# A change to a kernel

A Trainium2 kernel in raw Bass. Each change is traced through the code before it is run; then its result is given, and at the end why.

## The inputs

From the reference program:

~~~python
kernel_name = 'mk_decoder_postln_d2_seqx_r8_d1acb9'
~~~

The reference program's inputs, by name, type and shape:

~~~text
x: float32 [16, 128, 256]
ctx_2048: float32 [16, 128, 256]
L0_attn_W_in: float32 [256, 1156]
L0_attn_conv_w: float32 [640, 4]
L0_attn_conv_b: float32 [640]
L0_attn_dt_bias: float32 [4]
L0_attn_A_log: float32 [4]
L0_attn_D: float32 [4]
L0_attn_norm_w: float32 [512]
L0_attn_W_out: float32 [512, 256]
L0_xattn_Wq: float32 [512, 256]
L0_xattn_Wk: float32 [256, 64]
L0_xattn_Wv: float32 [256, 64]
L0_xattn_Wsk: float32 [256, 64]
L0_xattn_Wsv: float32 [256, 64]
L0_xattn_Wo: float32 [256, 256]
L0_ffn_weight: float8_e4m3fn [256, 256]
L0_ffn_weight_scale: float32 []
L0_ffn_input_scale: bfloat16 []
L1_attn_W_Q: float32 [16, 128, 256]
L1_attn_W_K: float32 [16, 128, 256]
L1_attn_W_V: float32 [16, 128, 256]
L1_attn_W_O: float32 [16, 256, 128]
L1_xattn_time_decay: float32 [256]
L1_xattn_time_first: float32 [256]
L1_ffn_w1: float32 [1024, 256]
L1_ffn_g1: float32 [256]
L1_ffn_w2: float32 [1024, 256]
L1_ffn_g2: float32 [256]
L1_ffn_w3: float32 [256, 1024]
L1_ffn_g3: float32 [1024]
~~~

## The kernel

This version passes the check below. Parts that the changes do not touch are left out, as marked.

~~~python
from contextlib import ExitStack
import concourse.bass as bass
from concourse import mybir
F32 = mybir.dt.float32
BF16 = mybir.dt.bfloat16
I32 = mybir.dt.int32
U8 = mybir.dt.uint8
FP8 = mybir.dt.float8e4
ACT = mybir.ActivationFunctionType
ALU = mybir.AluOpType
AX_X = mybir.AxisListType.X
B, T, D = 16, 128, 256
# ... lines 13 to 18 left out
AH, AE = 16, 128
FF = 1024
KF = FF // 128
MASKED = -1e30
ROUND = 1.5 * 2.0 ** 23
ATANH_HALF = 0.5493061443340549
LN_EPS, SSM_EPS, RMS_EPS = 1e-5, 1e-5, 1e-8
class Step:
    def __init__(self, t, parity, peeled):
        self.t, self.parity, self.peeled = t, parity, peeled
    def due(self, lag):
        if self.peeled:
            return [(self.t - lag, (self.t - lag) % 2)] if 0 <= self.t - lag < B else []
        return [(self.t - lag, (self.parity - lag) % 2)]
def pipeline(eng, step, depth):
# ... lines 34 to 36 left out
    with eng.Fori(head // 2, B // 2) as pair:
# ... lines 38 to 40 left out
    for t in range(B, B + depth):
        step(Step(t, t % 2, True))
def need(eng, sem, value):
    if isinstance(value, int) and value <= 0:
        return
    eng.wait_ge(sem, value)
def decoder(nc, a):
# ... lines 48 to 53 left out
    with ctx:
# ... lines 55 to 59 left out
        x_res = sb("x_res", [128, B, D])
# ... lines 61 to 91 left out
        wkvd = sb("wkvd", [128, KD, 2])
        dec = sb("dec", [128, KD])
        eu = sb("eu", [128, KD])
        g12 = sb("g12", [128, 2, D])
        g3 = sb("g3", [128, FF])
        wt1 = sb("wt1", [128, KD, FF], BF16)
        wt2 = sb("wt2", [128, KD, FF], BF16)
        wt3 = sb("wt3", [128, KF, D], BF16)
        tern = sb("tern", [128, 3, 8])
        cf = sb("cf", [128, 3])
        big = sb("big", [128, 4 * AH * AE * KD])
        wqk_a = big[:, 0:2 * KD * AH * AE].rearrange("p (w k n) -> p w k n", w=2, k=KD)
        wv_a = big[:, 2 * KD * AH * AE:3 * KD * AH * AE].rearrange("p (k n) -> p k n", k=KD)
        wo_a = big[:, 3 * KD * AH * AE:].rearrange("p (h n) -> p h n", h=AH)
        raw = [big[:, n * 2048:(n + 1) * 2048] for n in range(3)]
        tmp_lt = big[:, 3 * 2048:4 * 2048]
        w8t = tmp_lt[:, 0:KD * D]
        w8m = tmp_lt[:, KD * D:KD * D + KD * D // 4].bitcast(U8)
        work = sb("work", [128, 13312])
        room = [0]
        def take(shape, dt=F32):
# ... lines 113 to 118 left out
            assert room[0] <= 13312, room[0]
# ... lines 120 to 134 left out
        s_big = sem("s_big")
        s_out = sem("s_out")
        PREP_STEPS = 21
        ln_names = ["mamba", "cross", "fp8", "causal", "wkv", "ffn"]
        ln_sum = {n: sem(f"ln_sum_{n}") for n in ln_names}
        ln_rstd = {n: sem(f"ln_rstd_{n}") for n in ln_names}
        ln_done = {n: sem(f"ln_done_{n}") for n in ln_names}
# ... lines 142 to 149 left out
        def ln_power(pool, ph, i, p, kept=2):
            need(pool, ln_sum[ph], 3 * i + 3)
            need(pool, ln_done[ph], i + 1 - kept)
            settle(pool)
            nc.gpsimd.tensor_scalar(rstd[:, p, 0:1], mv[:, p, 1:2], LN_EPS, 1.0, ALU.add, ALU.mult)\
# ... lines 155 to 158 left out
        def ln_apply(dve, ph, i, p):
            need(dve, ln_rstd[ph], 2 * i + 2)
            nc.vector.tensor_scalar(x_res[:, i, :] if isinstance(i, int) else x_res[:, bass.ds(i, 1), :],
                                    res[:, p, :] if isinstance(i, int) else res[:, p:p + 1, :],
                                    mv[:, p, 0:1], rstd[:, p, 1:2],
                                    ALU.subtract, ALU.mult).then_inc(ln_done[ph], 1)
# ... lines 165 to 175 left out
        dts = take([4, B, NH])
        dt = take([B, NH])
        a_dt = take([B, NH])
# ... lines 179 to 188 left out
        xT_all = big[:, 8192:8192 + B * D].rearrange("p (i k t) -> p i k t", i=B, k=KD)
# ... lines 190 to 211 left out
        def mamba_sync(sp):
            def step(st):
# ... lines 214 to 217 left out
                if st.peeled and st.t == 1:
# ... lines 219 to 223 left out
        def mamba_tensor(pe):
            def step(st):
# ... lines 226 to 231 left out
                for i, p in st.due(2):
                    if st.peeled and st.t == 2:
# ... lines 234 to 240 left out
                    need(pe, ln_sum["mamba"], 3 * i - 5)
# ... lines 242 to 260 left out
                if st.peeled and st.t == 1:
                    need(pe, m_all, 16)
                    for s in range(B):
# ... lines 264 to 268 left out
                for i, p in st.due(3):
                    if st.peeled and st.t == 3:
                        need(pe, s_wout, 4)
                    need(pe, m_yte, i + 1)
                    need(pe, ln_sum["mamba"], 3 * i - 2)
                    need(pe, m_mix, 5 * i + 6 if not isinstance(i, int) else min(5 * i + 6, 5 * B))
# ... lines 275 to 288 left out
        def mamba_scalar(act):
            def step(st):
# ... lines 291 to 314 left out
                if st.peeled and st.t == 1:
                    r = bank[5][:, 0:B * NH].rearrange("p (i h) -> p i h", i=B)
# ... lines 317 to 333 left out
        def mamba_gpsimd(pool):
            def step(st):
                if st.peeled and st.t == 1:
                    need(pool, m_sp, 4)
                    nc.gpsimd.tensor_tensor(dt, dts[:, 1, :, :], dts[:, 3, :, :], ALU.add).then_inc(m_dt, 1)
                    need(pool, m_dt, 1)
                    nc.gpsimd.tensor_tensor(a_dt, dt, neg_a[:, :].unsqueeze(1).to_broadcast([128, B, NH]), ALU.mult).then_inc(m_dt, 1)
# ... lines 341 to 347 left out
                for i, p in st.due(2):
                    need(pool, m_sq, i + 1)
                    need(pool, ln_sum["mamba"], 3 * i - 5)
                    settle(pool)
                    nc.gpsimd.tensor_scalar(ms[:, p, 1:2], ms[:, p, 0:1], 1.0 / DI, SSM_EPS, ALU.mult, ALU.add).then_inc(m_rs, 1)
                    need(pool, m_rs, 2 * i + 1)
                    nc.gpsimd.tensor_tensor(ms[:, p, 2:3], ms[:, p, 1:2], half[:, 0:1], ALU.pow).then_inc(m_rs, 1)
                for i, p in st.due(3):
                    ln_power(pool, "mamba", i, p)
            pipeline(pool, step, 3)
        def mamba_vector(dve):
            def step(st):
# ... lines 360 to 371 left out
                for i, p in st.due(1):
                    need(dve, m_ev, 9 * i + 7)
                    for k in range(3):
                        for c in range(NCH):
                            if k > 0:
                                need(dve, m_conv, 15 * i + NCH * (k - 1) + c + 1)
                            nc.vector.scalar_tensor_tensor(cv[:, p, c, :], pad[:, p, c, 1 + k:1 + k + T], conv_w[:, c, k:k + 1],
                                                           cv[:, p, c, :], ALU.mult, ALU.add).then_inc(m_conv, 1)
                    need(dve, m_ev, 9 * i + 9)
                    need(dve, m_yg, i - 1)
                    nc.vector.scalar_tensor_tensor(zg[:, p, :], ez[:, p, :], 1.0, zc[:, p, :], ALU.add, ALU.mult).then_inc(m_zg, 1)
                for i, p in st.due(3):
                    need(dve, m_o, i + 1)
                    need(dve, m_rs, 2 * i + 2)
                    need(dve, ln_done["mamba"], i - 1)
                    nc.vector.scalar_tensor_tensor(res[:, p:p + 1, :], bank[6][:, 256:512].unsqueeze(1), ms[:, p, 2:3], row(x_res, i),
                                                   ALU.mult, ALU.add).then_inc(ln_sum["mamba"], 1)
                    ln_stats(dve, "mamba", i, p)
# ... lines 390 to 395 left out
                for i, p in st.due(1):
                    need(dve, m_th, i + 1)
                    need(dve, m_c, 3 * i - 3)
                    nc.vector.scalar_tensor_tensor(bcT[0:64, p, 0, :], ev[0:64, p, 4, :], 1.0, cv[0:64, p, 4, :], ALU.add, ALU.mult)\
                        .then_inc(m_silu, 1)
                    nc.vector.scalar_tensor_tensor(bcT[0:64, p, 1, :], ev[64:128, p, 4, :], 1.0, cv[64:128, p, 4, :], ALU.add, ALU.mult)\
                        .then_inc(m_silu, 1)
                    nc.vector.scalar_tensor_tensor(u[:, p, :, :], ev[:, p, 0:4, :], 1.0, cv[:, p, 0:4, :], ALU.add, ALU.mult)\
                        .then_inc(m_silu, 1)
                for i, p in st.due(4):
                    ln_apply(dve, "mamba", i, p)
                if st.peeled and st.t == 2:
# ... lines 408 to 459 left out
        def cross_sync(sp):
            sp.wait_ge(ln_done["mamba"], B)
# ... lines 462 to 469 left out
        def cross_tensor(pe):
            pe.wait_ge(ln_done["mamba"], B)
# ... lines 472 to 484 left out
            def scores_t(live, unit):
                s, c, j = unit // 4, unit // 2 % 2, 2 * (unit % 2)
                for i, p in live:
                    need(pe, c_ex, 16 * i + 2 * unit - 2)
                    if unit == 1:
                        need(pe, c_kte, upto(2 * i + 4, 2 * B))
# ... lines 491 to 501 left out
            def weighted_values(live, s):
                for i, p in live:
                    need(pe, c_ex, 16 * i + 8 * s + 8)
                    need(pe, c_ve, upto(i + 2, B))
# ... lines 506 to 511 left out
            def outputs_transposed(live, s):
                for i, p in live:
                    if s == 0:
                        need(pe, c_pve, 2 * i + 2)
                        need(pe, c_mte, upto(2 * i + 3, 2 * B))
# ... lines 517 to 522 left out
            def step(st):
                new, first, second, third = st.due(0), st.due(1), st.due(2), st.due(3)
# ... lines 525 to 552 left out
                for i, p in new:
# ... lines 554 to 563 left out
                for i, p in new:
# ... lines 565 to 575 left out
                outputs_transposed(third, 1)
                scores_t(second, 4)
                scores(first, 4)
                for i, p in first:
                    need(pe, c_pe, upto(2 * i + 4, 2 * B))
                    for s in range(2):
                        for k in range(KD):
                            last = nc.tensor.matmul(bank[6][:, 64 * s:64 * s + 64], xcT[:, p, 2 * s + k, :], wkv_x[:, s, k, 64:128],
                                                    start=k == 0, stop=k == 1)
                    last.then_inc(c_v, 1)
                scores_t(second, 5)
                scores(first, 5)
                weighted_values(second, 0)
                for i, p in third:
                    need(pe, c_on, 4 * i + 4)
                    for k in range(KD):
                        last = nc.tensor.transpose(bank[7][:, k * T:(k + 1) * T], on[:, k * 128:(k + 1) * 128], ident[:, :])
                    last.then_inc(c_nt, 1)
                scores_t(second, 6)
                scores(first, 6)
                for i, p in third:
                    need(pe, c_nte, i + 1)
                    for k in range(KD):
                        last = nc.tensor.matmul(bank[7][:, 0:D], onT[:, k, :], wo_x[:, k, :], start=k == 0, stop=k == 1)
                    last.then_inc(c_wo, 1)
# ... lines 601 to 606 stand in the diff
            def weights(live, unit):
                s, c, j = unit // 4, unit // 2 % 2, 2 * (unit % 2)
                for i, p in live:
                    if unit % 4 == 0:
                        need(act, c_pv, 2 * i - 1 + s)
                    need(act, c_st, 8 * i + unit + 1)
                    for b in range(2):
                        nc.scalar.activation(pT[s][:, c, :, j + b, :], bank[2 + j + b][:, :].rearrange("p (g t) -> p g t", g=4), ACT.Exp)\
# ... lines 615 to 624 stand in the diff
                        need(act, c_mt, 2 * i + n + 1)
                        nc.scalar.copy(qmT[:, 8 * n:8 * n + 8, :], bankb[7 - n].rearrange("p (h t) -> p h t", h=8)).then_inc(c_mte, 1)
                weights(second, 0)
                for i, p in new:
                    need(act, c_xt, i + 1)
                    need(act, c_v, i - 1)
                    nc.scalar.copy(xcT[:, p, KD:2 * KD, :], bank[6][:, 0:D].rearrange("p (k t) -> p k t", k=KD)).then_inc(c_xte, 1)
                weights(second, 1)
                weights(second, 2)
                for i, p in new:
                    need(act, c_pj, i + 1)
                    need(act, c_sp, 10 * i)
                    nc.scalar.activation(q_f, bank[6][:, 0:D], ACT.Copy, scale=float(XD) ** -0.5).then_inc(c_pe, 1)
                    nc.scalar.copy(k_f, bank[6][:, D:D + 128].rearrange("p (s g d) -> p s g d", s=2, g=XG)).then_inc(c_pe, 1)
                weights(second, 3)
                weights(second, 4)
                for i, p in first:
                    need(act, c_v, i + 1)
                    need(act, c_pv, 2 * i - 2)
                    nc.scalar.copy(v_tok[:, p, :, :, 0:XD], bank[6][:, 0:128].rearrange("p (s g d) -> p s g d", s=2, g=XG)).then_inc(c_ve, 1)
                weights(second, 5)
                weights(second, 6)
                for i, p in third:
                    need(act, c_nt, i + 1)
# ... lines 649 to 654 stand in the diff
            def step(st):
                for i, p in st.due(0):
                    need(pool, c_xt, i - 1)
                    need(pool, ln_done["mamba"], i + 1)
                    settle(pool)
                    nc.gpsimd.tensor_copy(xs_c[:, p:p + 1, :], row(x_res, i)).then_inc(c_xs, 1)
                    q_h = q_f.rearrange("p (h d) -> p h d", d=XD)
                    q_rh = q_r.rearrange("p (h d) -> p h d", d=XD)
                    need(pool, c_pe, 2 * i + 1)
                    need(pool, c_mt, 2 * i - 2)
                    settle(pool)
                    nc.gpsimd.tensor_copy(q_tok[:, p, :, 0:3 * XD].rearrange("p h (n d) -> p h n d", d=XD),
                                          q_h.unsqueeze(2).to_broadcast([128, XH, 3, XD])).then_inc(c_sp, 1)
                    need(pool, c_sp, 10 * i + 1)
                    settle(pool)
                    nc.gpsimd.tensor_tensor(q_rh, q_h, q_tok[:, p, :, 0:XD], ALU.subtract).then_inc(c_sp, 1)
                    need(pool, c_sp, 10 * i + 2)
                    settle(pool)
                    nc.gpsimd.tensor_copy(q_tok[:, p, :, 3 * XD:5 * XD].rearrange("p h (n d) -> p h n d", d=XD),
                                          q_rh.unsqueeze(2).to_broadcast([128, XH, 2, XD])).then_inc(c_sp, 1)
                    need(pool, c_sp, 10 * i + 3)
                    settle(pool)
                    nc.gpsimd.tensor_tensor(q_tok[:, p, :, 5 * XD:6 * XD], q_rh, q_tok[:, p, :, 3 * XD:4 * XD], ALU.subtract).then_inc(c_sp, 1)
                    k_h = k_f.rearrange("p s g d -> p (s g) d")
                    k_rh = k_r.rearrange("p s g d -> p (s g) d")
                    k_t = k_tok[:, :, :, 0, :].rearrange("p s g n -> p (s g) n")
                    k_u = k_tok[:, :, :, 1, :].rearrange("p s g n -> p (s g) n")
                    need(pool, c_pe, 2 * i + 2)
                    need(pool, c_kt, 2 * i)
                    settle(pool)
                    nc.gpsimd.tensor_copy(k_t[:, :, 0:XD], k_h).then_inc(c_sp, 1)
                    nc.gpsimd.tensor_copy(k_t[:, :, 3 * XD:7 * XD].rearrange("p g (n d) -> p g n d", d=2 * XD)[:, :, :, 0:XD],
                                          k_h.unsqueeze(2).to_broadcast([128, 2 * XG, 2, XD])).then_inc(c_sp, 1)
                    need(pool, c_sp, 10 * i + 6)
                    settle(pool)
                    nc.gpsimd.tensor_tensor(k_rh, k_h, k_t[:, :, 0:XD], ALU.subtract).then_inc(c_sp, 1)
                    need(pool, c_sp, 10 * i + 7)
                    settle(pool)
                    nc.gpsimd.tensor_copy(k_t[:, :, XD:7 * XD].rearrange("p g (n d) -> p g n d", d=3 * XD)[:, :, :, 0:XD],
                                          k_rh.unsqueeze(2).to_broadcast([128, 2 * XG, 2, XD])).then_inc(c_sp, 1)
                    need(pool, c_sp, 10 * i + 8)
                    settle(pool)
                    nc.gpsimd.tensor_tensor(k_t[:, :, 2 * XD:3 * XD], k_rh, k_t[:, :, XD:2 * XD], ALU.subtract).then_inc(c_sp, 1)
                    need(pool, c_sp, 10 * i + 9)
                    settle(pool)
                    nc.gpsimd.tensor_copy(k_u[:, :, 0:6 * XD], k_t[:, :, 0:6 * XD]).then_inc(c_sp, 1)
# ... lines 701 to 706 stand in the diff
                n, j = unit // 2, 2 * (unit % 2)
                for i, p in live:
                    need(dve, c_s, 8 * i + unit + 1)
                    for b in range(2):
                        nc.vector.tensor_reduce(mx[:, p, 2 * n:2 * n + 2, j + b], bank[b][:, :].rearrange("p (g k) -> p g k", g=2),
                                                AX_X, ALU.max).then_inc(c_mx, 1)
            def own_terms(live, s):
                half_h = slice(16 * s, 16 * s + 16)
                for i, p in live:
                    need(dve, c_mx, 16 * i + 8 * s + 8)
                    need(dve, c_qt, 2 * i + 2)
                    mx_h = mx[:, p, 4 * s:4 * s + 4, :].rearrange("p g j -> p (g j)")
                    part = [q_tok[:, p, half_h, OWN_TERM + n] for n in range(3)]
                    nc.vector.tensor_tensor(own[:, 0, half_h], neg_pos[:, half_h], mx_h, ALU.subtract).then_inc(c_qmm, 1)
                    nc.vector.tensor_tensor(part[0], neg_pos[:, half_h], mx_h, ALU.subtract).then_inc(c_qmm, 1)
                    need(dve, c_qmm, 10 * i + 5 * s + 2)
                    nc.vector.tensor_tensor(own[:, 1, half_h], own[:, 0, half_h], part[0], ALU.subtract).then_inc(c_qmm, 1)
                    nc.vector.tensor_tensor(part[1], own[:, 0, half_h], part[0], ALU.subtract).then_inc(c_qmm, 1)
                    need(dve, c_qmm, 10 * i + 5 * s + 4)
                    nc.vector.tensor_tensor(part[2], own[:, 1, half_h], part[1], ALU.subtract).then_inc(c_qmm, 1)
            def over_sums(live, s):
                for i, p in live:
                    o = bank[7][:, :].rearrange("p (j g d) -> p j g d", j=XR, d=32)
                    need(dve, c_ot, 2 * i + s + 1)
                    need(dve, c_nt, i)
                    nc.vector.reciprocal(rc[:, s, :, :].unsqueeze(3), o[:, :, :, XD:XD + 1]).then_inc(c_on, 1)
# ... lines 733 to 741 left out
            def step(st):
# ... lines 743 to 748 left out
                    need(dve, c_s, 8 * i)
                    for n in range(2):
                        need(dve, c_qt, 2 * i + n + 1)
                        nc.vector.tensor_copy(qT[:, 8 * n:8 * n + 8, :], bankb[n].rearrange("p (h t) -> p h t", h=8)).then_inc(c_qte, 1)
                for i, p in second:
                    need(dve, c_mt, 2 * i + 2)
                    nc.vector.tensor_copy(q_tok[:, p, :, OWN_TERM:QR], own_pos[:, :, :]).then_inc(c_own, 1)
                maxima(first, 0)
                for i, p in st.due(4):
                    ln_apply(dve, "cross", i, p)
                maxima(first, 1)
                over_sums(third, 0)
                maxima(first, 2)
                maxima(first, 3)
                own_terms(first, 0)
                over_sums(third, 1)
                maxima(first, 4)
                maxima(first, 5)
                values_out(second, 0)
                maxima(first, 6)
                for i, p in third:
                    need(dve, c_wo, i + 1)
                    need(dve, ln_done["cross"], i - 1)
                    nc.vector.tensor_tensor(res[:, p:p + 1, :], bank[7][:, 0:D].unsqueeze(1), row(x_res, i), ALU.add)\
                        .then_inc(ln_sum["cross"], 1)
                    ln_stats(dve, "cross", i, p)
# ... lines 775 to 780 stand in the diff
        f_e = take([D])
        f_s = take([D])
        f_q = take([D], BF16)
        f_qT = take([KD, T], BF16)
        GR, GW = 4, 4 * AE
        a_x = take([2, D])
        a_xT = take([2, KD, T])
        a_q = take([AH, T])
        a_k = take([AH, T])
        a_v = take([AH, AE])
        a_p = take([2, 4, T])
        a_pT = take([2, 4, T])
        a_z = take([AH, T])
        a_m = take([2, 4])
        a_sum = take([2, 4])
        a_r = take([2, 4])
        SEG = T + 1
        w_x = take([1, D])
        w_yT = take([KD, T])
        free_in = w_in[:, :, :].rearrange("p a b -> p (a b)")
        free_out = w_out[:, :, :].rearrange("p a b -> p (a b)")
        W4 = 2 * KD * SEG
        w_in4 = free_in[:, 0:W4].rearrange("p (a k s) -> p a k s", a=2, k=KD)
        w_sum = free_in[:, W4:2 * W4].rearrange("p (a k s) -> p a k s", a=2, k=KD)
        w_dec = free_in[:, 2 * W4:3 * W4].rearrange("p (a k s) -> p a k s", a=2, k=KD)
# ... lines 806 to 843 left out
        def middle_tensor(pe):
            pe.wait_ge(ln_done["cross"], B)
            bank7b = bank[7][:, :].bitcast(BF16)
            def step(st):
                lin, proj, attn, wkv = st.due(0), st.due(1), st.due(2), st.due(3)
                if st.peeled and st.t == 1:
                    pe.wait_ge(s_big, 64)
# ... lines 851 to 857 left out
                for n in range(GR + 3):
# ... lines 859 to 867 left out
                    for i, p in proj if n < GR else []:
# ... lines 869 to 872 left out
                        for w in range(2):
                            for j in range(4):
                                h = 4 * n + j
                                for k in range(KD):
                                    last = nc.tensor.matmul(bank[1 + w][:, j * T:(j + 1) * T], wqk_a[:, w, k, h * AE:(h + 1) * AE],
# ... lines 878 to 894 left out
                    for i, p in proj if 2 <= n <= GR + 1 else []:
                        need(pe, a_ve, 4 * i + n - 2)
                        for k in range(KD):
                            last = nc.tensor.matmul(bank[3][:, :], a_xT[:, p, k, :], wv_a[:, k, (n - 2) * GW:(n - 1) * GW],
# ... lines 899 to 920 left out
                    for i, p in wkv if n == 3 else []:
                        need(pe, w_xs, i + 1)
                        need(pe, ln_sum["fp8"], upto(3 * i + 10, 3 * B))
                        need(pe, a_xte, upto(i + 3, B))
# ... lines 925 to 934 left out
        def middle_scalar(act):
            act.wait_ge(ln_done["cross"], B)
            bank7b = bank[7][:, :].bitcast(BF16)
            def step(st):
                lin, proj, attn, wkv = st.due(0), st.due(1), st.due(2), st.due(3)
                if st.peeled and st.t == 2:
# ... lines 941 to 975 left out
        def middle_gpsimd(pool):
            pool.wait_ge(ln_done["cross"], B)
            nc.gpsimd.memset(w_in4.rearrange("p a k s -> p (a k) s")[:, :, 0:1], 0.0).then_inc(w_set, 1)
            nc.gpsimd.memset(w_dec.rearrange("p a k s -> p (a k) s")[:, :, 0:1], 0.0).then_inc(w_set, 1)
            def step(st):
# ... lines 981 to 983 left out
                for n in range(GR):
# ... lines 985 to 988 left out
                    for i, p in wkv if n == 1 else []:
                        need(pool, w_xt, i)
                        need(pool, ln_done["causal"], i + 1)
# ... lines 992 to 995 left out
                for i, p in lin:
                    need(pool, a_xt, i - 1)
                    need(pool, ln_done["fp8"], i + 1)
# ... lines 999 to 1003 left out
        def middle_vector(dve):
            dve.wait_ge(ln_done["cross"], B)
# ... lines 1006 to 1009 left out
            def quantise(i):
# ... lines 1011 to 1020 left out
                nc.vector.tensor_tensor(f_s, f_c[:, 0, :], f_e, ALU.add).then_inc(f_quant, 1)
                need(dve, f_quant, 6 * i + 5)
                nc.vector.tensor_tensor(f_q, f_s, f_e, ALU.subtract).then_inc(f_quant, 1)
            def recurrence(i, p):
# ... lines 1025 to 1029 left out
                nc.vector.tensor_tensor_scan(w_sum.rearrange("p a b c -> p (a b c)"), w_dec.rearrange("p a b c -> p (a b c)"),
                                             w_in4.rearrange("p a b c -> p (a b c)"), 0.0, ALU.mult, ALU.add).then_inc(w_kv, 1)
                need(dve, w_kv, 6 * i + 2)
                for k in range(KD):
                    nc.vector.scalar_tensor_tensor(w_nd[:, :, k, :], w_in4[:, :, k, 1:SEG], eu[:, k:k + 1], w_sum[:, :, k, 0:T],
                                                   ALU.mult, ALU.add).then_inc(w_kv, 1)
                need(dve, w_kv, 6 * i + 4)
                nc.vector.reciprocal(w_nd[:, 1, :, :], w_nd[:, 1, :, :]).then_inc(w_kv, 1)
# ... lines 1038 to 1040 left out
            def step(st):
                lin, proj, attn, wkv = st.due(0), st.due(1), st.due(2), st.due(3)
                for i, p in wkv:
                    need(dve, a_o, i + 1)
                    need(dve, ln_done["causal"], i)
                    nc.vector.tensor_tensor(res[:, LNC:LNC + 1, :], bank[6][:, 0:D].unsqueeze(1), row(x_res, i), ALU.add)\
                        .then_inc(ln_sum["causal"], 1)
                    ln_stats(dve, "causal", i, LNC, 1)
                for n in range(GR + 1):
# ... lines 1050 to 1058 left out
                    for i, p in attn if n < GR else []:
                        need(dve, a_ex, 16 * i + 4 * n + 4)
                        need(dve, a_nm, 4 * i + n - 1)
                        nc.vector.reciprocal(a_r[:, n % 2, :], a_sum[:, n % 2, :]).then_inc(a_rc, 1)
# ... lines 1063 to 1072 left out
                    for i, p in lin if n == 2 else []:
                        need(dve, f_o, i + 1)
                        need(dve, ln_done["fp8"], i)
                        nc.vector.scalar_tensor_tensor(res[:, LN8:LN8 + 1, :], bank[7][:, 0:D].unsqueeze(1), s_x[:, 2:3], row(x_res, i),
                                                       ALU.mult, ALU.add).then_inc(ln_sum["fp8"], 1)
# ... lines 1078 to 1080 left out
                for i, p in wkv:
                    recurrence(i, p)
                    need(dve, w_yt, i + 1)
                    need(dve, ln_done["wkv"], i)
                    nc.vector.tensor_tensor(res[:, LNW:LNW + 1, :], bank[7][:, 0:D].unsqueeze(1), row(x_res, i), ALU.add)\
# ... lines 1086 to 1090 left out
        MSX, RSX, AM1, AM2, RC1, RC2, F1, F2, HF1, HF2, MSH, RSH, AMH, AH_, RCH, FH = range(16)
# ... lines 1092 to 1099 left out
        g_hg = take([2, FF])
# ... lines 1101 to 1107 left out
        g_t = sem("g_t")
# ... lines 1109 to 1113 left out
        g_rh = sem("g_rh")
        g_g3 = sem("g_g3")
        g_am = sem("g_am")
        g_fh = sem("g_fh")
        g_hz = sem("g_hz")
# ... lines 1119 to 1122 left out
        def ffn_sync(sp):
            sp.wait_ge(ln_done["wkv"], B)
            def step(st):
                for i, p in st.due(0):
                    need(sp, ln_done["ffn"], i + 1)
                    sp.dma_start(row(a["out"], i), row(x_res, i)).then_inc(s_out, 16)
            pipeline(sp, step, 0)
            sp.wait_ge(s_out, 16 * B)
        def ffn_tensor(pe):
            pe.wait_ge(ln_done["wkv"], B)
            bank0, bank5 = bank[0][:, :].bitcast(BF16), bank[5][:, :].bitcast(BF16)
            def step(st):
                for i, p in st.due(1):
# ... lines 1136 to 1139 left out
                    last.then_inc(g_t, 1)
# ... lines 1141 to 1146 left out
                for i, p in st.due(1):
# ... lines 1148 to 1150 left out
                    for w, wt in enumerate((wt1, wt2)):
                        for n in range(2):
                            for k in range(KD):
                                last = nc.tensor.matmul(bank[1 + 2 * w + n][:, :], g_qT[:, p, 2 * w + k, :], wt[:, k, n * 512:(n + 1) * 512],
                                                        start=k == 0, stop=k == 1)
                    last.then_inc(g_up, 1)
                for i, p in st.due(4):
                    need(pe, g_the, i + 1)
                    need(pe, ln_sum["ffn"], 3 * i - 2)
                    for k in range(KF):
                        last = nc.tensor.matmul(bank[6][:, 0:D], g_hqT[:, k, :], wt3[:, k, :], start=k == 0, stop=k == KF - 1)
                    last.then_inc(g_dn, 1)
            pipeline(pe, step, 4)
        def ffn_scalar(act):
            act.wait_ge(ln_done["wkv"], B)
            bank0, bank5 = bank[0][:, :].bitcast(BF16), bank[5][:, :].bitcast(BF16)
            def step(st):
# ... lines 1168 to 1180 left out
                for i, p in st.due(1):
                    need(act, g_t, i + 1)
# ... lines 1183 to 1188 left out
                for i, p in st.due(3):
                    need(act, g_hz, i + 1)
                    need(act, g_th, i - 1)
                    nc.scalar.activation(g_hq[:, p, :], g_hg[:, p, :], ACT.Identity, bias=less_round[:, 0:1]).then_inc(g_hi, 1)
                for i, p in st.due(2):
                    need(act, g_hh, 3 * i + 3)
                    need(act, g_fh, 4 * i - 4)
                    need(act, g_mh, i)
                    nc.scalar.activation(g_junk, g_h[:, p, :], ACT.Square, accum_out=g_sc[:, p, MSH:MSH + 1]).then_inc(g_mh, 1)
            pipeline(act, step, 4)
        def ffn_gpsimd(pool):
            pool.wait_ge(ln_done["wkv"], B)
            def step(st):
                for i, p in st.due(0):
                    need(pool, g_ms, i + 1)
                    settle(pool)
                    nc.gpsimd.tensor_scalar(g_sc[:, p, RSX:RSX + 1], g_sc[:, p, MSX:MSX + 1], 1.0 / D, RMS_EPS, ALU.mult, ALU.add).then_inc(g_rs, 1)
                    need(pool, g_rs, 2 * i + 1)
                    nc.gpsimd.tensor_tensor(g_sc[:, p, MSX:MSX + 1], g_sc[:, p, RSX:RSX + 1], half[:, 0:1], ALU.pow).then_inc(g_rs, 1)
                for i, p in st.due(2):
                    need(pool, g_hh, 3 * i + 3)
                    need(pool, g_hi, i - 1)
                    nc.gpsimd.tensor_tensor(g_hg[:, p, :], g_h[:, p, :], g3[:, :], ALU.mult).then_inc(g_g3, 1)
                    need(pool, g_mh, i + 1)
                    settle(pool)
                    nc.gpsimd.tensor_scalar(g_sc[:, p, RSH:RSH + 1], g_sc[:, p, MSH:MSH + 1], 1.0 / FF, RMS_EPS, ALU.mult, ALU.add).then_inc(g_rh, 1)
                    need(pool, g_rh, 2 * i + 1)
                    nc.gpsimd.tensor_tensor(g_sc[:, p, MSH:MSH + 1], g_sc[:, p, RSH:RSH + 1], half[:, 0:1], ALU.pow).then_inc(g_rh, 1)
                for i, p in st.due(4):
                    ln_power(pool, "ffn", i, p)
            pipeline(pool, step, 4)
        def ffn_vector(dve):
            dve.wait_ge(ln_done["wkv"], B)
            def col(p, n, m=1):
                return g_sc[:, p, n:n + m]
            def step(st):
                for i, p in st.due(2):
                    need(dve, g_ex, 4 * i + 4)
                    need(dve, g_mh, i - 1)
                    need(dve, g_g3, i - 1)
                    for n in range(2):
                        nc.vector.scalar_tensor_tensor(g_h[:, p, n * 512:(n + 1) * 512], bank[1 + n][:, :], col(p, F1),
# ... lines 1231 to 1269 stand in the diff
                for i, p in st.due(4):
                    need(dve, g_dn, i + 1)
                    need(dve, g_fh, 4 * i + 4)
                    need(dve, ln_done["ffn"], i - 1)
                    nc.vector.scalar_tensor_tensor(res[:, p:p + 1, :], bank[6][:, 0:D].unsqueeze(1), col(p, FH), row(x_res, i),
                                                   ALU.mult, ALU.add).then_inc(ln_sum["ffn"], 1)
                    ln_stats(dve, "ffn", i, p)
                for i, p in st.due(5):
                    ln_apply(dve, "ffn", i, p)
            pipeline(dve, step, 5)
        MAMBA_LOADS, MAMBA_READY = 10, 10
        LATER_LOADS = 25
        s_neg = sem("s_neg")
        s_tern = sem("s_tern")
        s_tot = sem("s_tot")
        s_log = sem("s_log")
        s_dec = sem("s_dec")
        s_clamp = sem("s_clamp")
        def prepare_mamba_vector(dve):
            dve.wait_ge(s_const, 16 * MAMBA_LOADS)
            dve.wait_ge(s_neg, 1)
            nc.vector.tensor_scalar(neg_a[:, :], neg_a[:, :], -1.0, None, ALU.mult).then_inc(s_ready, 1)
            nc.vector.tensor_scalar(conv_w[:, :, :], conv_w[:, :, :], 0.5, None, ALU.mult).then_inc(s_ready, 1)
            nc.vector.tensor_scalar(conv_b[:, :], conv_b[:, :], 0.5, None, ALU.mult).then_inc(s_ready, 1)
            for h in range(NH):
                nc.vector.tensor_scalar(d_eye[:, h, :], ident[:, :], d_row[:, h:h + 1], None, ALU.mult).then_inc(s_ready, 1)
        def prepare_vector(dve):
            dve.wait_ge(s_later, 16 * LATER_LOADS)
            steps = [0]
            def link(ins):
# ... lines 1300 to 1309 stand in the diff
            link(nc.vector.scalar_tensor_tensor(w8m[:, :], w8t[:, :], -8.0, bits, ALU.mult, ALU.add))
            link(nc.vector.scalar_tensor_tensor(w8b[:, :, :].rearrange("p a b -> p (a b)"), w8t[:, :], 1.0, w8m[:, :].bitcast(FP8),
                                                ALU.add, ALU.mult))
            link(nc.vector.tensor_copy(s_x[:, 0:1], s_xb[:, :]))
            link(nc.vector.reciprocal(s_x[:, 1:2], s_x[:, 0:1]))
            link(nc.vector.tensor_tensor(s_x[:, 2:3], s_x[:, 0:1], s_w[:, :], ALU.mult))
            dve.wait_ge(s_tot, 1)
            link(nc.vector.tensor_scalar(tern[:, :, 1], bank[7][:, 0:3], 1.0 / (D * FF), None, ALU.mult))
            link(nc.vector.tensor_scalar(tern[:, :, 2], tern[:, :, 1], 1e-8, ATANH_HALF, ALU.add, ALU.mult))
            link(nc.vector.tensor_scalar(tern[:, :, 3], tern[:, :, 2], -1.0, None, ALU.mult))
# ... lines 1320 to 1333 stand in the diff
        def prepare_scalar(act):
            act.wait_ge(s_later, 16 * LATER_LOADS)
            nc.scalar.activation(dec[:, :], wkvd[:, :, 0], ACT.Exp).then_inc(s_dec, 1)
            act.wait_ge(s_clamp, 1)
# ... lines 1338 to 1343 stand in the diff
        @block.sync
        def _(sp):
            for dst, src in ((w_in, "W_in"), (ident, "ident"), (le, "le"), (gt, "gt"), (ones, "ones"),
                             (conv_w, "conv_w"), (conv_b, "conv_b"), (dt_bias, "dt_bias")):
                sp.dma_start(dst[tuple(slice(None) for _ in dst.shape)], a[src]).then_inc(s_const, 16)
            sp.dma_start(neg_a[:, :], a["A_log"].to_broadcast([128, NH])).then_inc(s_const, 16)
            sp.dma_start(d_row[:, :], a["D"].to_broadcast([128, NH])).then_inc(s_const, 16)
            mamba_sync(sp)
            cross_sync(sp)
            sp.wait_ge(ln_done["cross"], B)
            sp.dma_start(wo_a, a["WO"]).then_inc(s_big, 16)
            middle_sync(sp)
            ffn_sync(sp)
        @block.gpsimd
        def _(pool):
            nc.gpsimd.memset(half[:, :], -0.5).then_inc(s_ready, 1)
            nc.gpsimd.memset(less_round[:, :], -ROUND).then_inc(s_ready, 1)
            nc.gpsimd.memset(pad[:, :, :, 0:4].rearrange("p a b c -> p (a b) c"), 0.0).then_inc(s_ready, 1)
            for dst, src in ((identb, "identb"), (mask_q, "mask_q"), (mask_k, "mask_k"), (mask_c, "mask_c"), (wq_x, "x_Wq"),
                             (wkv_x, "x_Wkv"), (wo_x, "x_Wo"), (w8, "W8"), (wkvd, "wkvd")):
                pool.dma_start(dst[tuple(slice(None) for _ in dst.shape)], a[src]).then_inc(s_later, 16)
            for dst, src in ((q_tok[:, 0, :, :], "q_init"), (q_tok[:, 1, :, :], "q_init"), (k_tok[:, :, :, :, :], "k_init"),
                             (own_pos[:, :, :], "own_pos"), (v_init[:, 0, :, :, :], "v_init"), (v_init[:, 1, :, :, :], "v_init"),
                             (neg_pos[:, :], "neg_pos"), (raw[0], "w1"), (raw[1], "w2"), (raw[2], "w3")):
                pool.dma_start(dst, a[src]).then_inc(s_later, 16)
            for dst, src in ((s_w[:, :], "ws"), (s_xb[:, :], "is"), (g12[:, 0, :], "g1"), (g12[:, 1, :], "g2"), (g3[:, :], "g3")):
                pool.dma_start(dst, a[src].to_broadcast(list(dst.shape))).then_inc(s_later, 16)
            pool.dma_start(s_x[:, 0:1], a["ws"].to_broadcast([128, 1])).then_inc(s_later, 16)
            pool.wait_ge(s_ready, MAMBA_READY)
            pool.wait_ge(s_const, 16 * MAMBA_LOADS)
            mamba_gpsimd(pool)
            pool.wait_ge(s_later, 16 * LATER_LOADS)
            cross_gpsimd(pool)
            middle_gpsimd(pool)
            ffn_gpsimd(pool)
        @block.scalar
        def _(act):
            act.wait_ge(s_const, 16 * MAMBA_LOADS)
            nc.scalar.activation(neg_a[:, :], neg_a[:, :], ACT.Exp).then_inc(s_neg, 1)
            act.wait_ge(s_ready, MAMBA_READY)
            mamba_scalar(act)
            prepare_scalar(act)
            cross_scalar(act)
            middle_scalar(act)
            ffn_scalar(act)
        @block.tensor
        def _(pe):
            pe.wait_ge(s_const, 16 * MAMBA_LOADS)
# ... lines 1392 to 1398 stand in the diff
        @block.vector
        def _(dve):
            prepare_mamba_vector(dve)
            dve.wait_ge(s_ready, MAMBA_READY)
            mamba_vector(dve)
            prepare_vector(dve)
            cross_vector(dve)
            middle_vector(dve)
            ffn_vector(dve)
def constants(np, bf16):
    n = np.arange(128)
    eye = np.eye(128, dtype=np.float32)
    delta = n[:, None] - n[None, :]
    near = [np.where((delta >= 0) & (delta < w), 0.0, MASKED).astype(np.float32) for w in (64, 32)]
    causal = np.where(delta >= 0, 0.0, MASKED).astype(np.float32)
    slope = (2.0 ** (-8.0 * np.arange(XH) / XH)).astype(np.float32)
    slope_pos = slope[None, :] * n[:, None].astype(np.float32)
    def parts(m):
        one = m.astype(bf16)
        two = (m - one.astype(np.float32)).astype(bf16)
        return np.stack([one, two, (m - one.astype(np.float32) - two.astype(np.float32)).astype(bf16)], -1)
    own = parts(-slope_pos)
    q = np.zeros((128, XH, 64), bf16)
    q[:, :, 6 * XD:6 * XD + 3] = parts(slope)
    q[:, :, 6 * XD + 3:6 * XD + 6] = own
# ... lines 1424 to 1436 left out
def kernel(**inputs):
# ... lines 1438 to 1446 left out
    def channel_major(x):
        return x.reshape(B, T, KD, 128).transpose(3, 0, 2, 1).reshape(128, B, KD * T)
    kv = [np.concatenate([chunks(w["L0_xattn_" + k]), chunks(w["L0_xattn_" + v])], -1) for k, v in (("Wsk", "Wsv"), ("Wk", "Wv"))]
    arrays = {
# ... lines 1451 to 1457 left out
        "WQ": chunks(w["L1_attn_W_Q"].reshape(AH * AE, D).T), "WK": chunks(w["L1_attn_W_K"].reshape(AH * AE, D).T),
        "WV": chunks(w["L1_attn_W_V"].reshape(AH * AE, D).T), "WO": w["L1_attn_W_O"].transpose(2, 0, 1),
        "wkvd": np.stack([w["L1_xattn_time_decay"].reshape(KD, 128).T, w["L1_xattn_time_first"].reshape(KD, 128).T], -1),
# ... lines 1461 to 1468 left out
    aps["out"] = nc.dram_tensor("out", (128, B, D), F32, kind="ExternalOutput").ap()
# ... lines 1470 to 1472 left out
~~~

## The check

Each version is built for the chip and then run in the instruction-level simulator with its race detector on. The run must end, and the outputs must be finite and agree with the reference within bounds. A version can fail by a data race, a semaphore race, a deadlock, NaN or inf, wrong values, a read of memory that it has not written, or a refusal by the build. The simulator fills memory that was never written with NaN and refuses most reads of bytes that still belong to an earlier tile.

## Change 1, to the kernel above

~~~diff
--- before.py
+++ after.py
@@ -601,6 +601,8 @@
                 scores_t(second, 7)
                 scores(first, 7)
                 weighted_values(second, 1)
+                if st.peeled and st.t == 0:
+                    prepare_tensor(pe)
             pipeline(pe, step, 3)
         def cross_scalar(act):
             act.wait_ge(ln_done["mamba"], B)
@@ -615,10 +617,6 @@
                             .then_inc(c_ex, 1)
             def step(st):
                 new, first, second, third = st.due(0), st.due(1), st.due(2), st.due(3)
-                if st.peeled and st.t in (1, 2, 3):
-                    act.wait_ge(s_tern, PREP_STEPS)
-                    dst, src = ((wqk_a[:, 0, :, :], "WQ"), (wqk_a[:, 1, :, :], "WK"), (wv_a, "WV"))[st.t - 1]
-                    act.dma_start(dst, a[src]).then_inc(s_big, 16)
                 for i, p in second:
                     need(act, c_st, 8 * i)
                     for n in range(2):
@@ -649,6 +647,12 @@
                     need(act, c_wo, i)
                     nc.scalar.copy(onT.rearrange("p a b -> p (a b)"), bank[7][:, 0:D]).then_inc(c_nte, 1)
                 weights(second, 7)
+                if st.peeled and st.t == 0:
+                    prepare_logarithms(act)
+                if st.peeled and 3 <= st.t <= 5:
+                    act.wait_ge(s_tern, PREP_STEPS)
+                    dst, src = ((wqk_a[:, 0, :, :], "WQ"), (wqk_a[:, 1, :, :], "WK"), (wv_a, "WV"))[st.t - 3]
+                    act.dma_start(dst, a[src]).then_inc(s_big, 16)
             pipeline(act, step, 3)
         def cross_gpsimd(pool):
             pool.wait_ge(ln_done["mamba"], B)
@@ -701,6 +705,12 @@
                 for i, p in st.due(3):
                     ln_power(pool, "cross", i, p)
             pipeline(pool, step, 3)
+        def ternary_weights(dve, m):
+            need(dve, s_tern, PREP_STEPS - 6 + 2 * m)
+            nc.vector.tensor_scalar(tmp_lt, raw[m], tern[:, m, 3:4], None, ALU.is_lt).then_inc(s_tern, 1)
+            need(dve, s_tern, PREP_STEPS - 6 + 2 * m + 1)
+            nc.vector.scalar_tensor_tensor((wt1, wt2, wt3)[m][:, :, :].rearrange("p a b -> p (a b)"), raw[m], tern[:, m, 2:3], tmp_lt,
+                                           ALU.is_gt, ALU.subtract).then_inc(s_tern, 1)
         def cross_vector(dve):
             dve.wait_ge(ln_done["mamba"], B)
             def maxima(live, unit):
@@ -775,6 +785,8 @@
                 maxima(first, 7)
                 own_terms(first, 1)
                 values_out(second, 1)
+                if st.peeled and st.t < 3:
+                    ternary_weights(dve, st.t)
             pipeline(dve, step, 4)
         room[0] = 0
         f_c = take([1, D])
@@ -1231,39 +1243,48 @@
                                                        g_h2[:, p, n * 512:(n + 1) * 512], ALU.mult, ALU.mult).then_inc(g_hh, 1)
                     need(dve, g_hh, 3 * i + 2)
                     nc.vector.scalar_tensor_tensor(g_h[:, p, :], g_e[:, p, :], 1.0, g_h[:, p, :], ALU.add, ALU.mult).then_inc(g_hh, 1)
-                for i, p in st.due(3):
+                old, new = st.due(3), st.due(0)
+                for i, p in old:
                     need(dve, g_g3, i + 1)
                     nc.vector.tensor_reduce(col(p, AMH), g_hg[:, p, :], AX_X, ALU.max, apply_absolute_value=True).then_inc(g_am, 1)
-                    need(dve, g_am, i + 1)
-                    need(dve, g_rh, 2 * i + 2)
-                    nc.vector.tensor_scalar(col(p, AH_), col(p, AMH), col(p, MSH), 1e-4, ALU.mult, ALU.max).then_inc(g_fh, 1)
-                    need(dve, g_fh, 4 * i + 1)
-                    nc.vector.reciprocal(col(p, RCH), col(p, AH_)).then_inc(g_fh, 1)
-                    need(dve, g_fh, 4 * i + 2)
-                    nc.vector.tensor_scalar(col(p, RCH), col(p, RCH), col(p, MSH), 127.0, ALU.mult, ALU.mult).then_inc(g_fh, 1)
-                    nc.vector.tensor_scalar(col(p, FH), col(p, AH_), cf[:, 2:3], 1.0 / 127.0, ALU.mult, ALU.mult).then_inc(g_fh, 1)
-                    need(dve, g_fh, 4 * i + 3)
-                    nc.vector.tensor_scalar(g_hg[:, p, :], g_hg[:, p, :], col(p, RCH), ROUND, ALU.mult, ALU.add).then_inc(g_hz, 1)
-                for i, p in st.due(0):
+                for i, p in new:
                     need(dve, g_rs, 2 * i + 2)
                     need(dve, g_qz, 4 * i)
                     for w in range(2):
                         nc.vector.scalar_tensor_tensor(g_x[:, w:w + 1, :], row(x_res, i), col(p, MSX), g12[:, w:w + 1, :],
                                                        ALU.mult, ALU.mult).then_inc(g_gx, 1)
+                for i, p in old:
+                    need(dve, g_am, i + 1)
+                    need(dve, g_rh, 2 * i + 2)
+                    nc.vector.tensor_scalar(col(p, AH_), col(p, AMH), col(p, MSH), 1e-4, ALU.mult, ALU.max).then_inc(g_fh, 1)
+                for i, p in new:
                     need(dve, g_gx, 5 * i + 2)
                     nc.vector.tensor_reduce(col(p, AM1, 2), g_x, AX_X, ALU.max, apply_absolute_value=True).then_inc(g_gx, 1)
+                for i, p in old:
+                    need(dve, g_fh, 4 * i + 1)
+                    nc.vector.reciprocal(col(p, RCH), col(p, AH_)).then_inc(g_fh, 1)
+                for i, p in new:
                     need(dve, g_gx, 5 * i + 3)
                     nc.vector.tensor_scalar(col(p, AM1, 2), col(p, AM1, 2), 1e-4, 1.0 / 127.0, ALU.max, ALU.mult).then_inc(g_gx, 1)
+                for i, p in old:
+                    need(dve, g_fh, 4 * i + 2)
+                    nc.vector.tensor_scalar(col(p, RCH), col(p, RCH), col(p, MSH), 127.0, ALU.mult, ALU.mult).then_inc(g_fh, 1)
+                    nc.vector.tensor_scalar(col(p, FH), col(p, AH_), cf[:, 2:3], 1.0 / 127.0, ALU.mult, ALU.mult).then_inc(g_fh, 1)
+                for i, p in new:
                     need(dve, g_gx, 5 * i + 4)
                     need(dve, g_hh, 3 * i - 4)
                     nc.vector.reciprocal(col(p, RC1, 2), col(p, AM1, 2)).then_inc(g_gx, 1)
                     nc.vector.tensor_tensor(col(p, F1, 2), col(p, AM1, 2), cf[:, 0:2], ALU.mult).then_inc(g_f, 1)
+                for i, p in old:
+                    need(dve, g_fh, 4 * i + 3)
+                    nc.vector.tensor_scalar(g_hg[:, p, :], g_hg[:, p, :], col(p, RCH), ROUND, ALU.mult, ALU.add).then_inc(g_hz, 1)
+                for i, p in new:
                     need(dve, g_f, 2 * i + 1)
                     nc.vector.tensor_scalar(col(p, HF1, 2), col(p, F1, 2), 0.5, None, ALU.mult).then_inc(g_f, 1)
                     need(dve, g_gx, 5 * i + 5)
-                    need(dve, g_t, i - 1)
                     for w in range(2):
                         nc.vector.tensor_scalar(g_x[:, w, :], g_x[:, w, :], col(p, RC1 + w), ROUND, ALU.mult, ALU.add).then_inc(g_qz, 1)
+                    need(dve, g_t, i - 1)
                     for w in range(2):
                         need(dve, g_qz, 4 * i + 1 + w)
                         nc.vector.tensor_scalar(g_q[:, p, w, :], g_x[:, w, :], ROUND, None, ALU.subtract).then_inc(g_qz, 1)
@@ -1300,10 +1321,10 @@
                 steps[0] += 1
                 ins.then_inc(s_tern, 1)
                 dve.wait_ge(s_tern, steps[0])
+            nc.vector.tensor_scalar(eu[:, :], wkvd[:, :, 1], 60.0, -60.0, ALU.min, ALU.max).then_inc(s_clamp, 1)
             for m in range(3):
                 link(nc.vector.tensor_reduce(tern[:, m, 0:1], raw[m], AX_X, ALU.add, apply_absolute_value=True))
             assert steps[0] == 3
-            nc.vector.tensor_scalar(eu[:, :], wkvd[:, :, 1], 60.0, -60.0, ALU.min, ALU.max).then_inc(s_clamp, 1)
             bits = w8[:, :, :].rearrange("p a b -> p (a b)").bitcast(U8)
             link(nc.vector.tensor_scalar(w8m[:, :], bits, 0x7F, None, ALU.bitwise_and))
             link(nc.vector.tensor_scalar(w8t[:, :], w8m[:, :], 120.0, None, ALU.is_ge))
@@ -1320,14 +1341,9 @@
             dve.wait_ge(s_log, 2)
             link(nc.vector.tensor_tensor(cf[:, :], tern[:, :, 4], tern[:, :, 5], ALU.subtract))
             link(nc.vector.tensor_scalar(cf[:, :], cf[:, :], 0.5, None, ALU.mult))
-            for m, wt in enumerate((wt1, wt2, wt3)):
-                link(nc.vector.tensor_scalar(tmp_lt, raw[m], tern[:, m, 3:4], None, ALU.is_lt))
-                link(nc.vector.scalar_tensor_tensor(wt[:, :, :].rearrange("p a b -> p (a b)"), raw[m], tern[:, m, 2:3], tmp_lt,
-                                                    ALU.is_gt, ALU.subtract))
-            assert steps[0] == PREP_STEPS
+            assert steps[0] == PREP_STEPS - 6
         def prepare_tensor(pe):
             pe.wait_ge(s_tern, 3)
-            pe.wait_ge(ln_done["mamba"], B)
             for m in range(3):
                 last = nc.tensor.matmul(bank[7][:, m:m + 1], ones[:, :], tern[:, m, 0:1], start=True, stop=True)
             last.then_inc(s_tot, 1)
@@ -1338,6 +1354,7 @@
             nc.scalar.activation(eu[:, :], eu[:, :], ACT.Exp).then_inc(s_dec, 1)
             act.wait_ge(s_dec, 2)
             nc.scalar.activation(dec[:, :], dec[:, :], ACT.Exp, scale=-1.0).then_inc(s_dec, 1)
+        def prepare_logarithms(act):
             act.wait_ge(s_tern, 11)
             nc.scalar.activation(tern[:, :, 4], tern[:, :, 1], ACT.Ln, bias=1.0).then_inc(s_log, 1)
             nc.scalar.activation(tern[:, :, 5], tern[:, :, 1], ACT.Ln, bias=1.0, scale=-1.0).then_inc(s_log, 1)
@@ -1392,7 +1409,6 @@
             pe.wait_ge(s_ready, MAMBA_READY)
             mamba_tensor(pe)
             pe.wait_ge(s_later, 16 * LATER_LOADS)
-            prepare_tensor(pe)
             cross_tensor(pe)
             middle_tensor(pe)
             ffn_tensor(pe)
~~~

### Trace

1. Hunks in order.
- `cross_tensor`: `prepare_tensor(pe)` now runs at the end of peeled step 0 (bank 7 columns 0:3, `s_tot`).
- `cross_scalar`: the WQ/WK/WV loads move from the start of steps 1..3 to the end of peeled steps 3..5 (`big`, `s_tern`, `s_big`). `prepare_logarithms` goes to the end of step 0.
- `ternary_weights` is new, and `cross_vector` calls it at the end of steps 0..2 (`raw`, `tmp_lt`, `wt1..3`, `s_tern`).
- `ffn_vector`: due(3) and due(0) are interleaved, and the `g_t` wait moves down.
- `prepare_vector`: the `eu` clamp comes first, and the ternary links leave.
- `prepare_tensor` loses its `ln_done` wait. The logarithms are split off `prepare_scalar`. The Tensor block loses its early call.

2. Does moving `prepare_tensor` close a cycle? DVE stands in `dve.wait_ge(s_tot, 1)` before `cross_vector`. PE must finish step 0 first. At t=0, `due(1)`, `due(2)` and `due(3)` give `[]`, so only the `new` work runs. Pool issues `c_xs` after `ln_done["mamba"]`. ACT copies on `c_xt` and later on `c_pj`, with `need(act, c_v, i - 1)` and `need(act, c_sp, 10 * i)` skipped as nonpositive. Neither side printed here asks DVE for anything. The `qT` evacuation belongs with q transposes, whose input Pool makes only after `c_pe`; the header of that loop is left out. On the printed lines PE reaches the three matmuls and `s_tot` becomes 1.

3. Does ACT reach that point? `prepare_scalar` waits for `s_clamp`, now the first DVE instruction after `s_later`, and for its own `s_dec` 2. It no longer waits for `s_tern`. At the end of step 0 it waits for `s_tern` 11. The links are 3 sums, 4 on `w8`, 3 on `s_x`, then `tern[:, :, 1]` as number 11. That one needs `s_tot`, which PE gives without the logarithms. DVE then waits for `s_log` 2, given by the two Ln activations. The chain is PE, DVE, ACT, DVE, without a cycle.

4. Bank 7: mamba's last accesses are ordered by `pe.wait_ge(ln_done["mamba"], B)` at the head of `cross_tensor`, which replaces the deleted wait. DVE reads columns 0:3 at link 11. Formerly ACT could not enter cross before 11; now it can run step 0 earlier. Which PE write hits bank 7 next? x, projections and V use bank 6; scores use banks 0 and 1; transposed scores use 2 to 5. The `c_kte` wait sits at unit 1 of `scores_t`, whose banks are 4 and 5, which places the k transposes there. `bankb[7 - n]` for the transposes behind `c_mt` is consumed by ACT at second, so step 2. These need `q_tok` terms from `own_terms` by DVE in step 1, after all of `prepare_vector`. The printed accesses are therefore ordered; the k-transpose line itself is left out.

5. Semaphore numbering in `ternary_weights`: `prepare_vector` now ends at 3 + 4 + 3 + 3 + 2 = 15 = `PREP_STEPS - 6`, so the assert holds. m=0 waits 15, increments to 16, waits 16, increments to 17. m=1 waits 17 and 18, ending at 19. m=2 waits 19 and 20, ending at 21. Each wait covers the read-after-write on `tmp_lt` and the reuse of it. Only DVE increments `s_tern`, so no other increment meets these waits. The operand forms are those of the deleted links.

6. Memory of the ternary work: `raw` is `big[0:6144]` and `tmp_lt` is `big[6144:8192]`. `wqk_a` covers `big[0:8192]`. The loads still stand behind `act.wait_ge(s_tern, PREP_STEPS)`, so they cannot overwrite a live `raw`. `wv_a` starts at 8192, over `xT_all`, which mamba has finished with. Work tiles are separate from `big`. The last `wt3` write is covered by count 21, which ACT awaits before loads whose `s_big` PE awaits.

7. Does the wait for 21 stall ACT for ever? At the end of ACT step 3 it needs DVE's step 2. DVE step 2 needs PE and ACT only through their step 2. ACT has then issued all of step 3, so there is no cycle.

8. Do all three loads happen? `if st.peeled and 3 <= st.t <= 5` requires t = 3, 4 and 5 peeled for a depth of 3. The tail is `range(B, B + depth)`, 16..18, so all must be in the head. `pe.wait_ge(s_big, 64)` needs four loads of 16, one being WO. Were the head 4, only WQ would load and PE would stop for ever. Lines 34 to 36, which set `head`, are left out. Some bounds can be formed. `ffn_gpsimd` has depth 4 and calls `ln_power` at due(4) with `need(pool, ln_done[ph], i + 1 - kept)`. A head of 4 would make the first looped i zero and the register wait value -1. `ffn_tensor` would likewise have `3 * i - 2` = -2. `need` drops nonpositive values only for Python ints. That suggests a head larger than the depth, at least 6 for depth 4. For depth 3 it permits either 4 or 6. This remains the open point, not a proven fault.

9. FFN interleave. Old item t-3 and new item t have opposite parity, so their `g_sc` columns are disjoint. `g_am`, `g_fh`, `g_gx` and `g_f` keep their per-item increments: `g_fh` 1, 1, 2 and `g_gx` 2, 1, 1, 1. For new i=4 the waits are 22, 23, 24, 25, each reached by its own preceding increment. For old i=1, `g_fh` waits 5, 6, 7 follow increments 5, 6 and the pair 7, 8. The wait for 7 needs the RCH multiply, and DVE's queue is strict FIFO, so the first of the pair is the one that gives 7.

10. The moved `need(dve, g_t, i - 1)` now stands after the `g_x` rounding. It protects `g_q[:, p]` from the transposes of item i-2. `g_x` is read on DVE, and `need(dve, g_qz, 4 * i)` closes its reuse. The `g_q` writes still follow the `g_t` wait.

11. Does delaying `g_hz` behind `g_rs` deadlock? New at step t needs Pool's due(0), the first thing in Pool's step, which needs `g_ms` from ACT. The `g_ms` line is among those left out before ACT's due(1). ACT's due(3), which wants `g_hz`, stands after. Pool's previous `ln_power` needs `ln_sum["ffn"]` from DVE's previous step, already issued. At the tail `new` is empty and the old work runs alone. No cycle appears.

12. The early clamp reads `wkvd` after the `s_later` wait and writes `eu`; ACT waits for it through `s_clamp`. Nothing in DVE's preparation reads `eu`.

13. Weighing: the riskiest new access is the bank 7 write at step 0 against mamba and against DVE's read. `ln_done["mamba"]` closes the former, and DVE's own terms precede the step 2 write. The serious remaining risk is a hang if the peeled head for depth 3 stops before 5. The negative-wait evidence leans to a longer head, so the forecast is a pass with that reservation.

Verdict before the run: it passes the check (chance of passing: 69 in 100).

### Result

The version passed the check.

## Why change 1 passed

A near version deadlocked:

~~~text
DeadlockException: Deadlock detected!
simulate(): machine quiescent with 10 timeline(s) still parked — deadlock:
  Core 0: PE waits for ACT, ACT waits for DVE, DVE waits for PE.
  The program has branches, so an instruction said to be still to come may never run.
  Core 0: PE is stuck at I-3480 (EventSemaphore, just before kernel.py:568): c_xte (Sem152) is 0 and must be >= 1. ACT I-1704 (TensorCopy, kernel.py:629) would add 1, but comes 3 instructions after I-1700, where ACT is stuck; 7 more instructions would add to it.
[cut]
~~~

From that version to this one:

~~~diff
--- before.py
+++ after.py
@@ -648,4 +648,6 @@
                     nc.scalar.copy(onT.rearrange("p a b -> p (a b)"), bank[7][:, 0:D]).then_inc(c_nte, 1)
                 weights(second, 7)
+                if st.peeled and st.t == 0:
+                    prepare_logarithms(act)
                 if st.peeled and 3 <= st.t <= 5:
                     act.wait_ge(s_tern, PREP_STEPS)
@@ -1320,8 +1322,8 @@
                 ins.then_inc(s_tern, 1)
                 dve.wait_ge(s_tern, steps[0])
+            nc.vector.tensor_scalar(eu[:, :], wkvd[:, :, 1], 60.0, -60.0, ALU.min, ALU.max).then_inc(s_clamp, 1)
             for m in range(3):
                 link(nc.vector.tensor_reduce(tern[:, m, 0:1], raw[m], AX_X, ALU.add, apply_absolute_value=True))
             assert steps[0] == 3
-            nc.vector.tensor_scalar(eu[:, :], wkvd[:, :, 1], 60.0, -60.0, ALU.min, ALU.max).then_inc(s_clamp, 1)
             bits = w8[:, :, :].rearrange("p a b -> p (a b)").bitcast(U8)
             link(nc.vector.tensor_scalar(w8m[:, :], bits, 0x7F, None, ALU.bitwise_and))
@@ -1353,4 +1355,5 @@
             act.wait_ge(s_dec, 2)
             nc.scalar.activation(dec[:, :], dec[:, :], ACT.Exp, scale=-1.0).then_inc(s_dec, 1)
+        def prepare_logarithms(act):
             act.wait_ge(s_tern, 11)
             nc.scalar.activation(tern[:, :, 4], tern[:, :, 1], ACT.Ln, bias=1.0).then_inc(s_log, 1)
~~~

The weak place is the handshake over the ternary scale. DVE's link 11 stands behind `dve.wait_ge(s_tot, 1)`, and `s_tot` now comes from `prepare_tensor(pe)` at the end of PE's cross step 0. That step needs ACT's `c_xte` copies. ACT must therefore reach its own step 0 before it waits for `s_tern` 11. The line that keeps this is `if st.peeled and st.t == 0:` with `prepare_logarithms(act)` after ACT's step 0 work.

In the near version the wait for 11 and both Ln activations were the end of `prepare_scalar`, ahead of `cross_scalar`. The message gives the cycle: PE waits for ACT with `c_xte` at 0, ACT waits for DVE, DVE waits for PE. PE's semaphore is named. ACT's stop at I-1700 is likely `act.wait_ge(s_tern, 11)`, and DVE's is likely the `s_tot` wait.

Before the change the early ACT wait was harmless, because the Tensor block called `prepare_tensor(pe)` before `cross_tensor(pe)`. That call waited only for `s_tern` 3 and `ln_done["mamba"]`, which need nothing from ACT's cross phase.

The deciding rule, that an engine cannot pass an unmet wait in its own stream, is shown by the code and the message.

On a chip. No chip run of this version is shown, and a pass in the simulator leaves that open.

The trace in hindsight. Steps 2 and 3 decided it: on the printed lines PE's step 0 asks nothing of DVE but `s_tern` 3, which DVE gives before its `s_tot` wait, ACT enters cross without `s_tern`, and link 11 needs only `s_tot`. That is the cycle of the near version, found open.

The recount agrees: 3 + 4 + 3 + 3 + 2 = 15, then 17, 19 and 21.

Step 2 leaned on the left-out header of the `qT` loop, step 4 on the unseen k-transpose line, and step 11 on the unseen `g_ms` line. Step 8 inferred the head length from negative waits. The pass settles that doubt: `pe.wait_ge(s_big, 64)` needs all three loads at t = 3, 4 and 5, so those steps are peeled. It also shows that the simulator found no cycle in steps 2 and 11.

To carry over. When a producer call moves into a later phase of one engine, check that every engine which that phase depends on can reach it without first waiting, even through a third engine, for the moved result.
